# A change to a kernel

A Trainium2 kernel in Tile for eight cores. Each change is traced through the code before it is run; then its result is given, and at the end why.

## The inputs

From the reference program:

~~~python
kernel_name = 'mk_prb_d1_jaxref_r8_314585'
~~~

The reference program's inputs, by name, type and shape, before any split over the cores:

~~~text
L0_attn_x: bfloat16 [4, 1024, 256]
L0_attn_W_kvd: bfloat16 [256, 64]
L0_attn_b_kvd: bfloat16 [64]
L0_attn_W_ku: bfloat16 [64, 2048]
L0_attn_b_ku: bfloat16 [2048]
L0_attn_W_vu: bfloat16 [64, 2048]
L0_attn_b_vu: bfloat16 [2048]
L0_attn_W_kr: bfloat16 [64, 1024]
L0_attn_b_kr: bfloat16 [1024]
L0_attn_W_qd: bfloat16 [256, 192]
L0_attn_b_qd: bfloat16 [192]
L0_attn_W_qu: bfloat16 [192, 2048]
L0_attn_b_qu: bfloat16 [2048]
L0_attn_W_qr: bfloat16 [192, 1024]
L0_attn_b_qr: bfloat16 [1024]
L0_attn_W_o: bfloat16 [2048, 256]
L0_attn_b_o: bfloat16 [256]
L0_ffn_weight: bfloat16 [256, 256]
L0_ffn_bias: bfloat16 [256]
~~~

## The kernel

This version passes the check below.

~~~python
import numpy as np
import concourse.bass as bass
import concourse.tile as tile
from concourse import mybir
F32 = mybir.dt.float32
F16 = mybir.dt.float16
BF = mybir.dt.bfloat16
I32 = mybir.dt.int32
ACT = mybir.ActivationFunctionType
ALU = mybir.AluOpType
AX = mybir.AxisListType
PSUM = bass.MemoryType.PSUM
ALL = [list(range(8))]
def input_shard_spec():
    hb = "hbm"
    return {
        "L0_attn_x": (("core_a", "core_b"), None, None),
        "L0_attn_W_ku": (None, hb),
        "L0_attn_b_ku": (hb,),
        "L0_attn_W_vu": (None, hb),
        "L0_attn_b_vu": (hb,),
        "L0_attn_W_kr": (None, hb),
        "L0_attn_b_kr": (hb,),
        "L0_attn_W_qu": (None, hb),
        "L0_attn_b_qu": (hb,),
        "L0_attn_W_qr": (None, hb),
        "L0_attn_b_qr": (hb,),
        "L0_attn_W_o": (hb, None),
    }
def _tables():
    inv = 1.0 / 10000.0 ** (np.arange(0, 64, 2) / 64.0)
    ang = inv[:, None] * np.arange(1024)[None, :]
    c, s = np.cos(ang), np.sin(ang)
    cos = np.concatenate([c, c, c, c], 0).astype(np.float16)
    sin = np.concatenate([-s, s, -s, s], 0).astype(np.float16)
    return np.stack([cos, sin], 1)
def kernel(tc, ins, outs):
    nc = tc.nc
    g = lambda n: ins["L0_attn_" + n]
    out = outs[0]
    sc = float(1.0 / np.sqrt(192.0))
    ET = mybir.EngineType
    tabs_d = nc.inline_tensor(_tables(), name="ropetab")
    perm_d = nc.inline_tensor(np.eye(128, dtype=np.float16)[np.arange(128) ^ 32], name="perm")
    with (
        tc.tile_pool(name="cst", bufs=1) as cst,
        tc.tile_pool(name="wrk", bufs=2) as wrk,
        tc.tile_pool(name="pp", bufs=3) as pp,
        tc.tile_pool(name="psS", bufs=1, space=PSUM) as psS,
    ):
        S_, A_, V_, G_, T_ = nc.sync, nc.scalar, nc.vector, nc.gpsimd, nc.tensor
        PS = psS.tile([128, 8, 512], F32, name="PS")
        SS = [PS[:, 2 * j:2 * j + 2, :].rearrange("p b k -> p (b k)") for j in range(2)]
        cz = PS[:, 7, :]
        ring = [0]
        def mb():
            ring[0] ^= 1
            return PS[:, 4 + ring[0], :]
        def v3(ap, k, dt=F32):
            return ap.bitcast(dt).rearrange("p (b k) -> p b k", k=k)
        def c4(n=4):
            return v3(cz[:, 0:65 * n], 65)
        xr = g("x")[0].rearrange("(t p) c -> p t c", p=128)
        xt = [cst.tile([128, 4, 256], BF, name=f"xt{h}") for h in range(2)]
        permt = cst.tile([128, 128], F16, name="permt")
        idt = cst.tile([128, 128], F16, name="idt")
        wcat = cst.tile([128, 2, 256], BF, name="wcat")
        wkv = cst.tile([128, 1024], BF, name="wkv")
        wqua = cst.tile([128, 1024], BF, name="wqua")
        wqub = cst.tile([64, 1024], BF, name="wqub")
        browa = cst.tile([10, 128], BF, name="browa")
        browb = cst.tile([16, 128], BF, name="browb")
        wq1 = cst.tile([128, 512], BF, name="wq1")
        wq2 = cst.tile([128, 512], BF, name="wq2")
        wkr = cst.tile([128, 512], BF, name="wkr")
        tabs = cst.tile([128, 2, 1024], F16, name="tabs")
        wo = cst.tile([128, 8, 256], BF, name="wo")
        wf = cst.tile([128, 2, 256], BF, name="wf")
        bo = cst.tile([128, 2, 256], BF, name="bo")
        row = lambda ap, p=128: ap.rearrange("(t p) -> t p", p=p)
        S_.dma_start(xt[0][:, 0:2, :], xr[:, 0:2, :])
        A_.dma_start(xt[0][:, 2:4, :], xr[:, 2:4, :])
        A_.dma_start(permt[:], perm_d[:, :])
        A_.preload_act_table(ACT.Sqrt)
        S_.dma_start(wqua[:], g("W_qu")[0:128, :])
        S_.dma_start(wkv[0:64, :], g("W_ku")[:, :])
        S_.dma_start(wkv[64:128, :], g("W_vu")[:, :])
        S_.dma_start(wcat[:, :, 0:192], g("W_qd").rearrange("(k p) c -> p k c", p=128))
        S_.dma_start(wcat[:, :, 192:256], g("W_kvd").rearrange("(k p) c -> p k c", p=128))
        S_.dma_start(wqub[:], g("W_qu")[128:192, :])
        V_.memset(idt[:].bitcast(F32), 0.0)
        warm = cst.tile([128, 512], F16, name="warm")
        V_.memset(warm[:].bitcast(F32), 0.0)
        for _ in range(8):
            T_.matmul(PS[:, 6, :], warm[:, 0:128], warm[:], start=True, stop=True)
        G_.affine_select(idt[:], idt[:], pattern=[[-1, 128]], compare_op=ALU.not_equal, fill=1.0, base=0,
                         channel_multiplier=1)
        G_.dma_start(browa[0:1, :], row(g("b_qd")[0:128]))
        G_.dma_start(browa[1:2, 0:64], row(g("b_qd")[128:192], 64))
        G_.dma_start(browa[1:2, 64:128], row(g("b_kvd"), 64))
        G_.dma_start(browa[6:10, :], row(g("b_kr")))
        G_.dma_start(browa[2:6, :], row(g("b_qr")))
        G_.dma_start(browb[0:8, :], row(g("b_qu")))
        G_.dma_start(browb[8:16, :], row(g("b_vu")))
        S_.dma_start(xt[1][:], xr[:, 4:8, :])
        S_.dma_start(wkr[64:128, :], g("W_kr")[:, :])
        S_.dma_start(wq1[:], g("W_qr")[0:128, :])
        S_.dma_start(wq2[0:64, :], g("W_qr")[128:192, :])
        S_.dma_start(tabs[:, :, 0:512], tabs_d[:, :, 0:512])
        S_.dma_start(tabs[:, :, 512:1024], tabs_d[:, :, 512:1024])
        id16, perm = idt[:], permt[:]
        idb = cst.tile([128, 128], BF, name="idb")
        cmask = cst.tile([128, 128], BF, name="cmask")
        mhalf = cst.tile([128, 4], F32, name="mhalf")
        a1 = cst.tile([128, 4, 2, 64], F16, name="a1")
        a2 = cst.tile([128, 4, 2, 64], F16, name="a2")
        xnT = [cst.tile([128, 2, 512], F16, name=f"xnT{h}") for h in range(2)]
        m0 = [cst.tile([128, 512], F16, name=f"m0_{h}") for h in range(2)]
        m1 = [cst.tile([128, 512], F16, name=f"m1_{h}") for h in range(2)]
        KQ = [cst.tile([128, 8, 2, 512], F16, name=f"KQ{h}") for h in range(2)]
        Vt = [cst.tile([128, 4, 65], F16, name=f"Vt{h}") for h in range(2)]
        bT = cst.tile([128, 10], F32, name="bT")
        bTh = cst.tile([128, 16], BF, name="bTh")
        bqr = cst.tile([128, 4], F32, name="bqr")
        wkvT = cst.tile([128, 8, 128], BF, name="wkvT")
        wquTa = cst.tile([128, 8, 128], BF, name="wquTa")
        wquTb = cst.tile([128, 8, 64], BF, name="wquTb")
        lb = cst.tile([128, 4], F32, name="lb")
        Mt = cst.tile([128, 4, 256], F16, name="Mt")
        bwT = cst.tile([128, 2, 256], F16, name="bwT")
        bsum = cst.tile([128, 256], F32, name="bsum")
        bias2 = cst.tile([128, 256], F32, name="bias2")
        xb = [cst.tile([128, 4, 256], F32, name=f"xb{h}") for h in range(2)]
        a1v = a1[:].rearrange("p t e k -> p t (e k)")
        a2v = a2[:].rearrange("p t e k -> p t (e k)")
        eps = cst.tile([128, 1], F32, name="eps")
        V_.memset(eps[:], 1e-5)
        V_.memset(mhalf[:], -0.5)
        V_.memset(wq2[64:128, :].bitcast(F32), 0.0)
        V_.memset(wkr[0:64, :].bitcast(F32), 0.0)
        V_.memset(a2[64:128].rearrange("p a b c -> p (a b c)").bitcast(F32), 0.0)
        V_.memset(cmask[:], 0.0)
        for h in range(2):
            V_.memset(Vt[h][:, :, 64:65], 1.0)
        class LN:
            def __init__(s, h):
                s.h = h
            def stats(s, lo, hi):
                if lo == 0:
                    s.st = wrk.tile([128, 4, 6], F32, name="st")
                for t in range(lo, hi):
                    V_.bn_stats(s.st[:, t, :], xt[s.h][:, t, :])
            def rstd(s):
                s.mv = wrk.tile([128, 4, 2], F32, name="mv")
                for t in range(4):
                    V_.bn_aggr(s.mv[:, t, :], s.st[:, t, :])
                ve = wrk.tile([128, 4], F32, name="ve")
                s.rs = wrk.tile([128, 4], F32, name="rs")
                if s.h == 0:
                    A_.activation(ve[:], s.mv[:, :, 1], ACT.Sqrt, bias=eps[:])
                    V_.reciprocal(s.rs[:], ve[:])
                    A_.preload_act_table(ACT.Exp)
                    return
                V_.tensor_scalar_add(ve[:], s.mv[:, :, 1], 1e-5)
                G_.tensor_tensor(s.rs[:], ve[:], mhalf[:], op=ALU.pow)
            def scale(s, eng, lo=0, hi=4):
                if lo == 0:
                    s.xn = wrk.tile([128, 4, 256], F16, name="xn")
                for t in range(lo, hi):
                    eng.tensor_scalar(s.xn[:, t, :], xt[s.h][:, t, :], s.mv[:, t, 0:1], s.rs[:, t:t + 1],
                                     op0=ALU.subtract, op1=ALU.mult)
            def tr(s):
                px = v3(mb(), 512, F16)
                for t in range(4):
                    for k in range(2):
                        T_.transpose(px[:, k, t * 128:(t + 1) * 128], s.xn[:, t, k * 128:(k + 1) * 128], id16)
                V_.tensor_copy(xnT[s.h][:], px)
        def proj(h, m):
            pq = mb()
            for k in range(2):
                T_.matmul(pq, wcat[:, k, m * 128:(m + 1) * 128], xnT[h][:, k, :], start=(k == 0), stop=(k == 1))
            if m == 1:
                if h == 0:
                    V_.tensor_scalar_add(m1[h][:], pq, bT[:, 1:2])
                else:
                    A_.activation(m1[h][:], pq, ACT.Identity, bias=bT[:, 1:2])
                KTv = KQ[h][:, :, 0, :].rearrange("p (t e) s -> p t e s", e=2)
                src = m1[h][64:128, :].unsqueeze(1).broadcast_to([64, 4, 512])
                S_.dma_start(KTv[64:128, :, 0, :], src)
                S_.dma_start(KTv[0:64, :, 1, :], src)
            else:
                A_.activation(m0[h][:], pq, ACT.Identity, bias=bT[:, 0:1])
        def vals(h, b):
            pv = v3(b[:, 0:256], 128, F16)
            for b in range(4):
                T_.transpose(pv[:, b, :], m1[h][:, b * 128:(b + 1) * 128], id16)
            V_.tensor_copy(Vt[h][:, :, 0:64], pv[:, :, 64:128])
        class Prep:
            def __init__(s, h, t):
                s.h, s.t = h, t
                s.cs = slice(t * 128, (t + 1) * 128)
                tb = tabs[:, :, h * 512:(h + 1) * 512].unsqueeze(2).broadcast_to([128, 2, 2, 512])
                s.cos, s.sin = tb[:, 0], tb[:, 1]
            def key(s):
                s.r = wrk.tile([128, 2, 512], F16, name="raw", bufs=4)
                p = mb()
                T_.matmul(p, wkr[:, s.cs], m1[s.h][:], start=True, stop=True)
                A_.activation(s.r[:, 0, :], p, ACT.Identity, bias=bT[:, 6 + s.t:7 + s.t])
            def qry(s, first=False, p=None, swap=True):
                p = mb() if p is None else p
                T_.matmul(p, wq1[:, s.cs], m0[s.h][:], start=True, stop=False)
                T_.matmul(p, wq2[:, s.cs], m1[s.h][:], start=False, stop=True)
                if first:
                    V_.tensor_scalar(s.r[:, 1, :], p, sc, bqr[:, s.t:s.t + 1], op0=ALU.mult, op1=ALU.add)
                else:
                    A_.activation(s.r[:, 1, :], p, ACT.Identity, bias=bqr[:, s.t:s.t + 1], scale=sc)
                s.w = wrk.tile([128, 2, 512], F16, name="sw", bufs=4)
                s.rc = wrk.tile([128, 2, 512], F16, name="rc", bufs=4)
                if not first:
                    G_.tensor_mul(s.rc[:], s.r[:], s.cos)
                if swap and not first:
                    for a, b in ((0, 32), (32, 0), (64, 96), (96, 64)):
                        S_.dma_start(s.w[a:a + 32], s.r[b:b + 32])
            def lat(s, direct, pl=None):
                pl = mb() if pl is None else pl
                T_.matmul(pl, a1v[:, s.t], m0[s.h][:], start=True, stop=False)
                T_.matmul(pl, a2v[:, s.t], m1[s.h][:], start=False, stop=True)
                o, e = KQ[s.h][0:64, 2 * s.t + 1, 1, :], KQ[s.h][64:128, 2 * s.t, 1, :]
                if direct:
                    A_.activation(e, pl[64:128], ACT.Identity, bias=lb[64:128, s.t:s.t + 1], scale=sc)
                    A_.activation(o, pl[0:64], ACT.Identity, bias=lb[0:64, s.t:s.t + 1], scale=sc)
                else:
                    tmp = wrk.tile([128, 512], F16, name="lat")
                    A_.activation(tmp[:], pl, ACT.Identity, bias=lb[:, s.t:s.t + 1], scale=sc)
                    S_.dma_start(o, tmp[0:64])
                    S_.dma_start(e, tmp[64:128])
            def fast(s):
                pw = SS[1].rearrange("p (j k) -> p j k", j=2)
                for j in range(2):
                    T_.matmul(pw[:, j, :], perm, s.r[:, j, :], start=True, stop=True)
                V_.tensor_mul(s.rc[:], s.r[:], s.cos)
                V_.tensor_scalar_mul(lb[:], cz[:, 16:20], sc)
                V_.tensor_mul(s.w[:], pw, s.sin)
            def swap(s, banks):
                for j, p in enumerate(banks):
                    T_.matmul(p, perm, s.r[:, j, :], start=True, stop=True)
                    V_.tensor_mul(s.w[:, j, :], p, s.sin[:, j, :])
            def rope(s, direct, eng, swe=None):
                (swe or eng).tensor_mul(s.w[:], s.w[:], s.sin)
                s.add(direct, eng)
            def add(s, direct, eng):
                e, o = KQ[s.h][0:64, 2 * s.t, :, :], KQ[s.h][64:128, 2 * s.t + 1, :, :]
                if direct:
                    V_.tensor_add(e, s.rc[0:64], s.w[0:64])
                    eng.tensor_add(o, s.rc[64:128], s.w[64:128])
                else:
                    ra = wrk.tile([128, 2, 512], F16, name="ra")
                    eng.tensor_add(ra[:], s.rc[:], s.w[:])
                    S_.dma_start(e, ra[0:64])
                    S_.dma_start(o, ra[64:128])
        def outw(j):
            pm = v3(mb(), 256)
            for h in range(4 * j, 4 * j + 4):
                t, e = h // 2 - 2 * j, h % 2
                T_.matmul(pm[e * 64:(e + 1) * 64, t, :], wkvT[:, h, 64:128], wo[:, h, :], start=True, stop=True)
            A_.copy(Mt[:, 2 * j:2 * j + 2, :], pm)
        def outb():
            pb = mb()[:, 0:256]
            for h in range(8):
                T_.matmul(pb, bTh[:, 8 + h:9 + h].broadcast_to([128, 128]), wo[:, h, :],
                          start=(h == 0), stop=(h == 7))
            V_.scalar_tensor_tensor(bias2[:], pb, 2.0, bsum[:], op0=ALU.mult, op1=ALU.add)
        def resid(h):
            G_.tensor_add(xb[h][:], xt[h][:], bias2[:].unsqueeze(1).broadcast_to([128, 4, 256]))
        bwn = cst.tile([128, 2, 256], F16, name="bwn")
        def ffnw():
            al = cst.tile([128, 2], F32, name="al")
            V_.tensor_reduce(al[:], wf[:], axis=AX.X, op=ALU.add, apply_absolute_value=True)
            V_.tensor_scalar_mul(al[:], al[:], 1.0 / 512.0)
            G_.tensor_scalar(bwn[:], wf[:], 0.0, 2.0, op0=ALU.is_ge, op1=ALU.mult)
            for t in range(2):
                G_.tensor_scalar(bwn[:, t, :], bwn[:, t, :], 1.0, al[:, t:t + 1], op0=ALU.subtract, op1=ALU.mult)
        def ffnt():
            p = v3(mb()[:, 0:256], 256, F16)
            for k in range(2):
                for t in range(2):
                    T_.transpose(p[:, k, t * 128:(t + 1) * 128], bwn[:, t, k * 128:(k + 1) * 128], id16)
            V_.tensor_copy(bwT[:], p)
        every = [cst.tile([128, 8, 256], BF, name=f"ev{i}") for i in range(8)]
        mine = [cst.tile([128, 256], BF, name=f"mi{i}") for i in range(8)]
        cn = [cst.tile([128, 8, 64], F16, name=f"cn{i}") for i in range(8)]
        units = []
        class Unit:
            def __init__(s, *parts):
                s.parts, s.nh, s.n, o = [], 0, 0, 0
                for i, heads in parts:
                    heads = list(heads)
                    nk = 128 * (i + 1)
                    st = 512 if i == 2 else nk
                    s.parts.append((i, heads, o, st, nk, s.nh, s.n))
                    o += st * len(heads)
                    s.nh += len(heads)
                    s.n += (i + 1) * len(heads)
                s.i, s.heads = s.parts[0][0], s.parts[0][1]
            def score(s, i, h, dst, lo, hi):
                hf, ii = i // 4, i % 4
                q = KQ[hf][:, h, 1, ii * 128:(ii + 1) * 128]
                cuts = [lo] + [c for c in (512,) if lo < c < hi] + [hi]
                for a, b in zip(cuts, cuts[1:]):
                    diag = b == 128 * (i + 1)
                    T_.matmul(dst[:, a - lo:b - lo], q, KQ[a // 512][:, h, 0, a % 512:a % 512 + b - a],
                              start=True, stop=not diag)
                    if diag:
                        T_.matmul(dst[:, b - lo - 128:b - lo], idb[:], cmask[:], start=False, stop=True)
            def scores(s):
                s.S = SS[s.b]
                for i, heads, o, st, nk, e0, b0 in s.parts:
                    for h in heads:
                        s.score(i, h, s.S[:, o:o + nk], 0, nk)
                        o += st
            def half(s, j):
                w, b = s.n * 64, s.bk[j]
                j = sorted(s.bk).index(b)
                s.score(s.i, s.heads[0], PS[:, b, 0:w], j * w, j * w + w)
            def whole(s):
                a, b = sorted(s.bk)
                if b == a + 1:
                    return [PS[:, a:b + 1, 0:s.n * 64]]
                return [PS[:, j:j + 1, 0:s.n * 64] for j in (a, b)]
            def rowmax(s):
                s.nm = wrk.tile([128, 8], F32, name="nm", bufs=4)
                if s.bk:
                    w = s.whole()
                    for j, v in enumerate(w):
                        V_.tensor_reduce(s.nm[:, j:j + 1], v, axis=AX.XY, op=ALU.max, negate=True)
                    if len(w) > 1:
                        V_.tensor_tensor(s.nm[:, 0:1], s.nm[:, 0:1], s.nm[:, 1:2], op=ALU.min)
                    return
                for i, heads, o, st, nk, e0, b0 in s.parts:
                    n = len(heads)
                    v = s.S[:, o:o + n * st].rearrange("p (e k) -> p e k", k=st)[:, :, 0:nk]
                    V_.tensor_reduce(s.nm[:, e0:e0 + n], v, axis=AX.X, op=ALU.max, negate=True)
            def exp(s):
                s.P = pp.tile([128, 8, 128], F16, name="P")
                if s.bk:
                    w = s.whole()
                    P = s.P[:, 0:s.n, :].rearrange("p b k -> p (b k)").rearrange("p (v j k) -> p v j k", v=len(w),
                                                                                 k=s.n * 64)
                    for j, v in enumerate(w):
                        A_.activation(P[:, j], v, ACT.Exp, bias=s.nm[:, 0:1])
                    return
                for i, heads, o, st, nk, e0, b0 in s.parts:
                    for e in range(len(heads)):
                        A_.activation(s.P[:, b0:b0 + i + 1, :].rearrange("p b k -> p (b k)"), s.S[:, o:o + nk],
                                      ACT.Exp, bias=s.nm[:, e0 + e:e0 + e + 1])
                        o, b0 = o + st, b0 + i + 1
            def tr(s, split, tiles):
                tiles = [t() for t in tiles]
                m = (s.n + (s is units[-1])) // 2 if split else 5 * s.n // 8
                s.Tp = [(tiles[0], 0, m), (tiles[-1], m, s.n)]
                for Tp, lo, hi in s.Tp:
                    for b in range(lo, hi):
                        T_.transpose(Tp[:, b, :], s.P[:, b, :], id16)
            def copy(s):
                s.PT = pp.tile([128, 8, 128], F16, name="PT")
                for (Tp, lo, hi), f in zip(s.Tp, (V_.tensor_copy, A_.copy)):
                    f(s.PT[:, lo:hi, :], Tp[:, lo:hi, :])
            def pv(s, ctx, c0):
                for i, heads, o, st, nk, e0, b0 in s.parts:
                    for e in range(len(heads)):
                        for b in range(i + 1):
                            T_.matmul(ctx[:, c0, :], s.PT[:, b0 + b, :], Vt[b // 4][:, b % 4, :],
                                      start=(b == 0), stop=(b == i))
                        c0, b0 = c0 + 1, b0 + i + 1
        def norm(ctx, dsts):
            lo, hi = dsts[0][0], dsts[-1][1]
            rl = wrk.tile([128, 4], F32, name="rl", bufs=4)
            V_.reciprocal(rl[:, lo:hi], ctx[:, lo:hi, 64])
            def mul():
                for a, b, dst in dsts:
                    V_.tensor_mul(dst, ctx[:, a:b, 0:64],
                                  rl[:, a:b].unsqueeze(2).broadcast_to([128, b - a, 64]))
            return mul
        class Out:
            def __init__(s, cc, i):
                s.cc, s.i, s.hf, s.ii = cc, i, i // 4, i % 4
            po = cz[:, 256:512]
            def ffn(s):
                for k in range(2):
                    T_.matmul(s.po, xnT[s.hf][:, k, s.ii * 128:(s.ii + 1) * 128], bwT[:, k, :],
                              start=(k == 0), stop=False)
            def tr(s, lo=0, hi=4, tile=None):
                s.pt = tile() if tile else v3(s.po, 128, F16)
                cnf = cn[s.i][:].rearrange("p h k -> p (h k)")
                for t in range(lo, hi):
                    T_.transpose(s.pt[:, t, :], cnf[:, t * 128:(t + 1) * 128], id16)
            def evac(s, lo=0, hi=4, eng=None):
                if lo == 0:
                    s.cT = wrk.tile([128, 4, 128], F16, name="cT")
                (eng or A_.copy)(s.cT[:, lo:hi, :], s.pt[:, lo:hi, :])
            def mm(s, lo=0, hi=4):
                for t in range(lo, hi):
                    T_.matmul(s.po, s.cT[:, t, :], Mt[:, t, :], start=False, stop=(t == 3))
            def send(s):
                i, cc = s.i, s.cc
                V_.scalar_tensor_tensor(mine[i][:], xb[s.hf][:, s.ii, :], 0.5, s.po, op0=ALU.mult, op1=ALU.add)
                cc.remote_dma_broadcast_einops(every[i][:], mine[i][:], remote_sem=cc.sems[i],
                                               repeat="R p f -> S p R f")
            def fin(s, last=False):
                i, cc = s.i, s.cc
                cc.wait_inc(cc.sems[i], 16, acquire=[every[i][:]])
                o = wrk.tile([128, 4, 256], BF, name="o")
                ev = every[i][:].rearrange("p (b e) c -> p b e c", e=2)
                dst = out[:, i * 128:(i + 1) * 128, :].rearrange("b p c -> p b c")
                for eng, q, lo, hi in ((V_, S_, 0, 2), (V_, A_, 2, 4)) if last else ((G_, S_, 0, 4),):
                    eng.tensor_add(o[:, lo:hi], ev[:, lo:hi, 0, :], ev[:, lo:hi, 1, :])
                    q.dma_start(dst[:, lo:hi], o[:, lo:hi])
        def body(cc):
            L0, L1 = LN(0), LN(1)
            V_.tensor_copy(idb[:], id16)
            L0.stats(0, 4)
            L0.rstd()
            G_.affine_select(cmask[:], cmask[:], pattern=[[-1, 128]], compare_op=ALU.is_ge,
                             fill=-1.0e9, base=0, channel_multiplier=1)
            G_.dma_start(wo[:], g("W_o").rearrange("(h d) c -> d h c", d=128))
            G_.dma_start(wf[:], ins["L0_ffn_weight"].rearrange("(t p) c -> p t c", p=128))
            G_.dma_start(bo[:, 0, :], g("b_o")[:].partition_broadcast(128))
            G_.dma_start(bo[:, 1, :], ins["L0_ffn_bias"][:].partition_broadcast(128))
            G_.tensor_add(bsum[:], bo[:, 0, :], bo[:, 1, :])
            def wtr(src, dst, n, b, copy):
                p = PS[:, b, :].bitcast(BF)[:, 0:8 * n].rearrange("p (h k) -> p h k", k=n)
                for h in range(8):
                    T_.transpose(p[:, h, :], src[:, h * 128:(h + 1) * 128], idb[0:n, 0:n])
                copy(dst[:], p)
            def btr(src, n, dst):
                p = cz[:, 0:n // 2].bitcast(BF)
                T_.transpose(p, src[:], idb[0:n, 0:n])
                V_.tensor_copy(dst[:], p)
            L0.scale(V_)
            wtr(wqua, wquTa, 128, 0, A_.copy)
            L0.tr()
            wtr(wkv, wkvT, 128, 2, A_.copy)
            btr(browa, 10, bT)
            btr(browb, 16, bTh)
            V_.tensor_scalar_mul(bqr[:], bT[:, 2:6], sc)
            proj(0, 1)
            proj(0, 0)
            wtr(wqub, wquTb, 64, 3, V_.tensor_copy)
            pr = {(h, t): Prep(h, t) for h in range(2) for t in range(4)}
            q, q2 = pr[0, 0], pr[0, 1]
            L1.stats(0, 2)
            q.key()
            q.qry(first=True)
            pa = SS[0].rearrange("p (j t e k) -> p j t e k", j=2, t=4, e=2)
            pl = cz[:, 16:20]
            for h in range(8):
                T_.matmul(pa[:, 0, h // 2, 1 - h % 2, :], wquTa[:, h, :], wkvT[:, h, 0:64], start=True, stop=True)
            for h in range(8):
                T_.matmul(pa[0:64, 1, h // 2, 1 - h % 2, :], wquTb[:, h, :], wkvT[:, h, 0:64], start=True, stop=True)
            for h in range(8):
                e = 1 - h % 2
                T_.matmul(pl[e * 64:(e + 1) * 64, h // 2:h // 2 + 1], wkvT[:, h, 0:64], bTh[:, h:h + 1],
                          start=True, stop=True)
            A_.copy(a1[:], pa[:, 0])
            A_.copy(a2[0:64], pa[0:64, 1])
            q.fast()
            q.lat(True)
            q2.key()
            q2.qry(p=cz, swap=False)
            q2.lat(False, PS[:, 6, :])
            q.add(True, V_)
            for t in range(4):
                hs = [2 * t, 2 * t + 1]
                units[len(units):] = [Unit((3, hs)), Unit((2, hs)), Unit((1, hs), (0, hs))]
            n1 = len(units)
            K0 = n1 + 2
            order = (5, 6, 7, 4)
            for i, hs in ((5, (0, 1, 2, 3)), (6, (0, 1, 2, 3)), (5, (4, 5, 6, 7)), (6, (4, 5, 6, 7)),
                          (7, range(8)), (4, range(8))):
                units[len(units):] = [Unit((i, [h])) for h in hs]
            N = len(units)
            for k in range(N):
                units[k].b, j = k % 2, 2 * (k - K0)
                units[k].bk = (j % 5, (j + 1) % 5) if k >= K0 + 2 else None
            done = {i: max(k for k in range(N) if units[k].i == i) for i in order}
            nop = lambda: (lambda: None)
            xy, zz, pe, md = [], {}, {}, {}
            K = lambda h, t: (lambda: pr[h, t].key())
            Q = lambda h, t: (lambda: pr[h, t].qry())
            L = lambda h, t: (lambda: pr[h, t].lat(False))
            R = lambda h, t, d, e: (lambda: pr[h, t].rope(d, e))
            P = lambda h, t: [K(h, t), Q(h, t), L(h, t)]
            early = {0: [L(0, 2), K(0, 3)], 1: [Q(0, 3), L(0, 3)]}
            xy += [lambda: outw(0), lambda: outw(1), lambda: proj(1, 1), lambda: proj(1, 0), K(1, 0), Q(1, 0), L(1, 0)]
            xy += [lambda: vals(1, mb())] + P(1, 1) + P(1, 2) + P(1, 3) + [outb, ffnt]
            zz = {0: [lambda: pr[0, 1].add(True, V_), lambda: vals(0, cz)],
                  2: [R(0, 2, False, V_), L1.tr], 3: [ffnw],
                   11: [R(1, 2, False, G_)], 12: [R(1, 3, False, G_)],
                  10: [lambda: resid(0)], 18: [lambda: resid(1)]}
            yy = {8: [R(1, 0, False, V_)], 9: [R(1, 1, False, V_)],3: [lambda: pr[0, 3].rope(False, G_, V_)]}
            outs_ = {i: Out(cc, i) for i in range(8)}
            def at(n, f):
                zz.setdefault(n, []).append(f)
            for j, i in enumerate((3, 2, 1, 5, 6, 0, 7)):
                o, e = outs_[i], n1 + 1 + 4 * j
                at(e, o.tr)
                at(e, o.evac)
                at(e + 1, o.ffn)
                at(e + 1, o.mm)
                md[e + 2] = o.send
                at(e + 4, lambda o=o: o.fin())
            o = outs_[order[-1]]
            TB = [lambda b=b: v3(PS[:, b, :], 128, F16) for b in range(8)]
            x, y = units[N - 2].bk
            fb, = set(range(5)) - set(units[N - 2].bk) - set(units[N - 1].bk)
            def part():
                o.po = PS[:, fb, 256:512]
                o.ffn()
                o.mm(0, 2)
            at(N - 3, lambda: o.tr(0, 2, TB[fb]))
            at(N - 3, lambda: o.evac(0, 2))
            at(N - 2, part)
            def finish(k):
                u = units[k]
                if k < n1:
                    ctx = c4()
                    u.pv(ctx, 0)
                    return lambda: norm(ctx, [(e0, e0 + len(hs), cn[i][:, hs[0]:hs[0] + len(hs), :])
                                              for i, hs, o, st, nk, e0, b0 in u.parts])
                h, ctx = u.heads[0], c4()
                if k == N - 1:
                    ctx = v3(PS[:, 6, 0:260], 65)
                u.pv(ctx, h % 4)
                lo, hi = {N - 3: (0, 2), N - 2: (2, 3), N - 1: (3, 4)}.get(k, (0, 4 if h % 4 == 3 else 0))
                if hi:
                    return lambda: norm(ctx, [(lo, hi, cn[u.i][:, h // 4 * 4 + lo:h // 4 * 4 + hi, :])])
                return lambda: (lambda: None)
            pr[0, 2].key()
            units[0].scores()
            L1.stats(2, 4)
            units[0].rowmax()
            pr[0, 2].qry()
            units[1].scores()
            units[1].rowmax()
            q2.swap([PS[:, 6, :], cz])
            units[0].exp()
            for k in range(K0):
                units[k + 1].exp()
                for f in early.get(k, []):
                    f()
                units[k].tr(False, TB[6:7])
                units[k + 2].scores()
                units[k].copy()
                for f in yy.get(k, []):
                    f()
                units[k + 2].rowmax()
                if k == 0:
                    L1.rstd()
                    L1.scale(G_)
                if xy and k > 1:
                    xy.pop(0)()
                (finish(k - 1) if k else nop)()()
                if xy and k > 1:
                    xy.pop(0)()
                for f in zz.get(k, []):
                    f()
            assert not xy
            units[K0 + 2].half(0)
            for k in range(K0, N - 1):
                units[k + 1].exp()
                if k in md:
                    md[k]()
                if k + 2 < N:
                    units[k + 2].half(1)
                    units[k + 2].rowmax()
                if k + 3 < N:
                    units[k + 3].half(0)
                units[k].tr(True, TB[5:7])
                nrm = finish(k - 1)
                units[k].copy()
                nrm()()
                for f in zz.get(k, []):
                    f()
            units[N - 1].tr(True, [TB[x], TB[5]])
            units[N - 1].copy()
            o.tr(2, 3, TB[y])
            o.evac(2, 3)
            finish(N - 2)()()
            finish(N - 1)()()
            o.tr(3, 4, TB[y])
            o.evac(3, 4, V_.tensor_copy)
            o.mm(2, 4)
            o.send()
            o.fin(True)
        with tc.collective(replica_groups=ALL, shared_outs=[e[:] for e in every], sems=8) as cc:
            with tc.manual_schedule(engines={ET.PE, ET.Activation, ET.DVE, ET.Pool}):
                body(cc)
~~~

## The check

Each version is built for the chip and then run in the instruction-level simulator with its race detector on. The run must end, and the outputs must be finite and agree with the reference within bounds. A version can fail by a data race, a semaphore race, a deadlock, NaN or inf, wrong values, a read of memory that it has not written, or a refusal by the build. The simulator fills memory that was never written with NaN and refuses most reads of bytes that still belong to an earlier tile. Tile gives a tile its slot at its first write; tiles of one tag take their slots in the order in which the code first writes them, while other ready work may be reordered; a deadlock over slots is found when the kernel is built.

## Change 1, to the kernel above

~~~diff
--- before.py
+++ after.py
@@ -264,11 +264,19 @@
                 t, e = h // 2 - 2 * j, h % 2
                 T_.matmul(pm[e * 64:(e + 1) * 64, t, :], wkvT[:, h, 64:128], wo[:, h, :], start=True, stop=True)
             A_.copy(Mt[:, 2 * j:2 * j + 2, :], pm)
+        ob = cst.tile([128, 2], F16, name="ob")
         def outb():
+            pb = mb()[:, 0:2]
+            for c in range(2):
+                for h in range(8):
+                    T_.matmul(pb[:, c:c + 1], wo[:, h, c * 128:(c + 1) * 128], bTh[:, 8 + h:9 + h],
+                              start=(h == 0), stop=(h == 7))
+            V_.tensor_copy(ob[:], pb)
+        def outb2():
             pb = mb()[:, 0:256]
-            for h in range(8):
-                T_.matmul(pb, bTh[:, 8 + h:9 + h].broadcast_to([128, 128]), wo[:, h, :],
-                          start=(h == 0), stop=(h == 7))
+            for c in range(2):
+                T_.matmul(pb[:, c * 128:(c + 1) * 128], ob[:, c:c + 1].broadcast_to([128, 128]), id16,
+                          start=True, stop=True)
             V_.scalar_tensor_tensor(bias2[:], pb, 2.0, bsum[:], op0=ALU.mult, op1=ALU.add)
         def resid(h):
             G_.tensor_add(xb[h][:], xt[h][:], bias2[:].unsqueeze(1).broadcast_to([128, 4, 256]))
@@ -492,11 +500,12 @@
             P = lambda h, t: [K(h, t), Q(h, t), L(h, t)]
             early = {0: [L(0, 2), K(0, 3)], 1: [Q(0, 3), L(0, 3)]}
             xy += [lambda: outw(0), lambda: outw(1), lambda: proj(1, 1), lambda: proj(1, 0), K(1, 0), Q(1, 0), L(1, 0)]
-            xy += [lambda: vals(1, mb())] + P(1, 1) + P(1, 2) + P(1, 3) + [outb, ffnt]
+            xy += [lambda: vals(1, mb())] + P(1, 1) + P(1, 2) + P(1, 3) + [outb2, ffnt]
             zz = {0: [lambda: pr[0, 1].add(True, V_), lambda: vals(0, cz)],
                   2: [R(0, 2, False, V_), L1.tr], 3: [ffnw],
                    11: [R(1, 2, False, G_)], 12: [R(1, 3, False, G_)],
                   10: [lambda: resid(0)], 18: [lambda: resid(1)]}
+            zz.setdefault(9, []).append(outb)
             yy = {8: [R(1, 0, False, V_)], 9: [R(1, 1, False, V_)],3: [lambda: pr[0, 3].rope(False, G_, V_)]}
             outs_ = {i: Out(cc, i) for i in range(8)}
             def at(n, f):
@@ -548,7 +557,7 @@
                 units[k + 1].exp()
                 for f in early.get(k, []):
                     f()
-                units[k].tr(False, TB[6:7])
+                units[k].tr(k > 11, TB[5:7] if k > 11 else TB[6:7])
                 units[k + 2].scores()
                 units[k].copy()
                 for f in yy.get(k, []):
~~~

### Trace

1. Hunks in order.
 - Hunk 1 adds the tile `ob` (`cst`, [128, 2], F16). It turns `outb` into 16 one-column matmuls into `mb()[:, 0:2]` plus a DVE copy into `ob`. It also adds `outb2`: two matmuls into `mb()[:, 0:256]`, then the old `scalar_tensor_tensor` into `bias2`.
 - Hunk 2 puts `outb2` where `outb` stood in `xy`, and appends `outb` to `zz[9]`.
 - Hunk 3 makes `tr` use `split=True` with `TB[5:7]` (banks 5 and 6) for k > 11 in the first loop, instead of bank 6 alone.

2. Arithmetic of the new `outb`. The stationary operand `wo[:, h, c * 128:(c + 1) * 128]` is [128 d, 128 columns], and the moving operand `bTh[:, 8 + h:9 + h]` is [128 d, 1]. The output is [128, 1] with out[n] = sum over d of wo[d, h, c*128+n] * b_vu[h*128+d], accumulated over h. Rows 8 to 15 of `browb` hold `b_vu`, and `btr(browb, 16, bTh)` makes them columns 8 to 15. Both operands are BF16 in SBUF and the output is fp32 in PSUM. `pl[e * 64:(e + 1) * 64, h // 2:h // 2 + 1]` is already a one-column matmul of the same kind with a `bTh` column as moving operand.

3. Does the start flag of c = 1 damage column 0? For c = 0 the flags run h = 0 start to h = 7 stop; only afterwards does c = 1, h = 0 clear bits over the bank. The Trainium skill's PSUM page states that such a clear touches bits and not data, and that the danger is a group still open. Group 0 adds nothing more, so column 0 keeps its sum. Columns 0 and 1 are then both written on all 128 partitions before `V_.tensor_copy(ob[:], pb)` reads them.

4. Arithmetic of `outb2`. The stationary operand is `ob[:, c:c + 1].broadcast_to([128, 128])`, so every column m holds ob[p, c]; the moving operand is `id16`[p, n]. The result is out[m, n] = ob[n, c], that is, the value for output column c*128+n on every partition m. The two halves fill columns 0:128 and 128:256 of `pb`, which is the layout the removed code produced. Both operands are F16. The second start clears bits only, and the first half is a finished single matmul. The added rounding is F16, about 2^-11 relative, on a bias term whose sum ends in the BF16 tile `mine`. An overflow above 65504 would need a huge product of bias and weight, and nothing in the printed lines suggests one.

5. Is `ob` written before it is read, and is `bias2` ready for `resid(0)`? The list `xy` has 7 + 1 + 9 + 2 = 19 entries; indices 14 to 16 are `P(1, 3)`, 17 is `outb2`, 18 is `ffnt`. Pops start at k = 2, two per trip: k = 2 takes 0 and 1, k = 9 takes 14 and 15, k = 10 takes 16 and 17, k = 11 takes 18. `zz[9]` runs at the end of k = 9, so `outb` writes `ob` one trip before `outb2` reads it. `zz[10]`, holding `resid(0)`, runs after both pops of k = 10, so `bias2` is written first in program order, and the DVE-to-Pool dependency through `bias2` is visible to Tile's tracking. `assert not xy` holds at K0 = 14.

6. Does `zz.setdefault(9, []).append(outb)` land on the right dictionary? The real `zz` literal has just been assigned, replacing the empty one, and has no key 9. Later `at` calls use `setdefault` and begin at e = 13, so none overwrites it. `outb` is a function defined earlier in `kernel`, and its late call sees `ob`.

7. The extra `mb()` call in k = 9 flips the bank of every later caller: `L(1, 3)`, `outb2`, `ffnt`. Could one hold its bank past another's reuse? Each of them writes and evacuates its bank inside its own call, and `L1.tr` at k = 2 precedes the flip. All are slices of the tile `PS`, whose accesses Tile tracks per bank, so a write following an evacuation gets a wait. No operand is tied to a particular parity.

8. Hunk 3: n1 = 12 and K0 = 14, so it affects k = 12 and k = 13. There `units[12]` and `units[13]` are `Unit((5, [0]))` and `Unit((5, [1]))`, with n = 6. With split, m = (6 + 0) // 2 = 3: blocks 0 to 2 go to bank 5, blocks 3 to 5 to bank 6. `copy` zips the same `Tp` ranges, so DVE copies 0:3 from bank 5 and ACT copies 3:6 from bank 6; `PT` is complete at 0:6, and `pv` reads b0 + b for b in 0 to 5. `TB` is built above the loop, and each entry is [128, 8, 128] F16, so block indices up to 5 fit.

9. Who else is in bank 5 at k = 12? `xy` ended at k = 11, so the last possible user is `ffnt`, evacuated by `V_.tensor_copy(bwT[:], p)` before the k = 12 transposes in program order. Scores at k = 12 and 13 go to `SS[s.b]`, banks 0 to 3; the contexts and `Out.tr` use `cz`, bank 7. After the loop, `units[16].half(0)` has j = 4, bk = (4, 0): bank 4. `units[14].tr` uses banks 5 and 6 as it did before. The two engines now read different banks, where formerly both read bank 6, so this adds no same-bank pair.

10. Could the moved work make a cycle of waits? Within each of the four engines that `manual_schedule` lists, program order is kept, and every new wait points backwards: PE on `ob` from DVE, DVE on `pb` from PE, PE bank 5 on the `ffnt` copy. No pool tag gains a rotating tile, as `ob` is a single `cst` tile of 4 bytes per partition before padding. Both `pb` and `ob` have [128, 2], so the DVE cast copy has matching shapes and writes SBUF, which carries no narrow-PSUM-write concern.

11. Weighing: operands, shapes, order and banks all close. The riskiest new access is the `outb2` read of `ob` in k = 10, closed by `zz.setdefault(9, []).append(outb)` running a full trip earlier. Next is bank 5 at k = 12, closed by `xy` being exhausted at k = 11 and by tracking on `PS`. The forecast is that the version passes.

Verdict before the run: it passes the check (chance of passing: 93 in 100).

### Result

The version passed the check.

## Why change 1 passed

A near version read memory that it had not written, or went out of bounds:

~~~text
concourse.bass_interp.WorkerFailure: Worker process crashed during simulation: 1 (exit code 1), 2 (exit code 1), 3 (exit code 1), 4 (exit code 1), 5 (exit code 1), 6 (exit code 1), 7 (exit code 1), 8 (exit code 1)
Worker 1 raised RuntimeError: Attempt to read data for sbuf tensor bias2_186 (id: 49) accessed memory that's uninitialized
(The other workers' errors are in this exception's `raised`, and on stderr.)
~~~

From that version to this one:

~~~diff
--- before.py
+++ after.py
@@ -501,9 +501,10 @@
             early = {0: [L(0, 2), K(0, 3)], 1: [Q(0, 3), L(0, 3)]}
             xy += [lambda: outw(0), lambda: outw(1), lambda: proj(1, 1), lambda: proj(1, 0), K(1, 0), Q(1, 0), L(1, 0)]
-            xy += [lambda: vals(1, mb())] + P(1, 1) + P(1, 2) + P(1, 3) + [outb, lambda: (outb2(), ffnt())]
+            xy += [lambda: vals(1, mb())] + P(1, 1) + P(1, 2) + P(1, 3) + [outb2, ffnt]
             zz = {0: [lambda: pr[0, 1].add(True, V_), lambda: vals(0, cz)],
                   2: [R(0, 2, False, V_), L1.tr], 3: [ffnw],
                    11: [R(1, 2, False, G_)], 12: [R(1, 3, False, G_)],
                   10: [lambda: resid(0)], 18: [lambda: resid(1)]}
+            zz.setdefault(9, []).append(outb)
             yy = {8: [R(1, 0, False, V_)], 9: [R(1, 1, False, V_)],3: [lambda: pr[0, 3].rope(False, G_, V_)]}
             outs_ = {i: Out(cc, i) for i in range(8)}
~~~

The easiest thing to break was the order of `bias2`: `outb2` writes it, and `resid(0)`, which is `zz[10]`, reads it on Pool. From k = 2 each trip pops `xy` twice, while entries remain, before running its `zz` entries. `xy` has 7 + 1 + 9 + 2 = 19 entries, so k = 10 pops indices 16 and 17.

Here index 17 is `outb2`, so `bias2` is written before `resid(0)`. `zz.setdefault(9, []).append(outb)` makes that possible, because `ob` is written one trip earlier without taking an `xy` place.

In the near version index 17 was `outb`, and `lambda: (outb2(), ffnt())` at index 18 was popped at k = 11. `resid(0)` at k = 10 then read a tile no instruction had written. The message names `bias2_186` as uninitialized; it does not name the reader, but `resid` is its only printed reader.

The rule comes from the code and the message: Tile makes a read of a tile wait for its data only if the write is issued earlier in the program, and here the simulator refused the read of bytes never written. The original kernel was protected because its one-step `outb` stood at index 17.

The split at k = 12 and 13 also holds: `copy` walks the same `s.Tp` ranges that `tr` filled, 0:3 and 3:6.

On a chip. No chip run of this version is shown, and a pass in the simulator leaves that open.

The trace in hindsight. Step 5 decided it: it recounted 19 `xy` entries, placed `outb2` at index 17 in k = 10, and put `resid(0)` after both pops. The near run confirms that this order matters.

Step 10 is false in "PE bank 5 on the `ffnt` copy". `ring` starts at 0, so odd calls of `mb()` give bank 5; `outb2` makes call 33 and `ffnt` call 34, hence bank 4. Bank 5 was last evacuated by the `scalar_tensor_tensor` of `outb2`, also before k = 12, so the conclusion stands. Step 9 names `ffnt` only as the last possible user of bank 5; by the same count the actual last user is `outb2`.

Step 4 left the data's magnitude to unseen inputs; the pass settles F16 range and rounding for the check's inputs.

To carry over. When one step is split into two inside a queue drained at a fixed rate per trip, recount which trip pops the final write and check it against consumers pinned to a trip number, as `resid(0)` is to `zz[10]`.
